# A change to a kernel

A Trainium2 kernel in raw Bass. Each change is traced through the code before it is run; then its result is given, and at the end why.

## The inputs

The reference program's inputs, by name, type and shape:

~~~text
x: float32 [50000, 64]
src: int32 [50000]
dst: int32 [50000]
edge_attr_64: float32 [50000, 64]
edge_type_2: int32 [50000]
L0_gnn_weight: float32 [64, 64]
L0_gnn_bias: float32 [64]
L1_gnn_W: float32 [128, 64]
L1_gnn_b: float32 [64]
L2_gnn_W_l: float32 [64, 256]
L2_gnn_b_l: float32 [256]
L2_gnn_W_r: float32 [64, 256]
L2_gnn_b_r: float32 [256]
L2_gnn_W_e: float32 [64, 256]
L2_gnn_att: float32 [4, 64]
L2_gnn_bias: float32 [64]
L2_gnn_gamma: float32 [64]
L2_gnn_beta: float32 [64]
L3_gnn_W0: float32 [2, 64, 64]
L3_gnn_Ws0: float32 [64, 64]
L3_gnn_b0: float32 [64]
L3_gnn_W1: float32 [2, 64, 64]
L3_gnn_Ws1: float32 [64, 64]
L3_gnn_b1: float32 [64]
L3_gnn_W2: float32 [2, 64, 64]
L3_gnn_Ws2: float32 [64, 64]
L3_gnn_b2: float32 [64]
~~~

## The kernel

This version passes the check below. Parts that the changes do not touch are left out, as marked.

~~~python
import concourse.bass as bass
from concourse import mybir
from contextlib import ExitStack
P = 128
F = 64
HEADS = 4
HF = HEADS * F
HS = 7
BODY = 2 * HS
NBLK = 4
NEG = -1.0e30
SKIP = 2 ** 20
WT = HS + 1
# ... lines 14 to 17 left out
BAND = 2
# ... lines 19 to 24 left out
def build_gnn(nc, a, out):
    f32, bf16, i32 = mybir.dt.float32, mybir.dt.bfloat16, mybir.dt.int32
    ALU, ACT, AX = mybir.AluOpType, mybir.ActivationFunctionType, mybir.AxisListType
    N = a["x"].shape[0]
# ... lines 29 to 33 left out
    NS = T // HS
# ... lines 35 to 60 left out
    gat_rows = scratch("gat_rows", (F, NP))
# ... lines 62 to 67 left out
    with ctx:
        sb = lambda name, shape, dt=f32: ctx.enter_context(nc.sbuf_tensor(name, shape, dt))
        sem = lambda name: ctx.enter_context(nc.semaphore(name))
        bank = [ctx.enter_context(nc.psum_tensor(f"bank{i}", [P, 512], f32)) for i in range(8)]
        ident = sb("ident", [P, P])
        x_sb = sb("x_sb", [P, T, F])
        early = sb("early", [P, 12 * T + 2 * (T + BODY)])
# ... lines 75 to 81 left out
        no_edge = sb("no_edge", [P, T])
# ... lines 83 to 93 left out
        o_col = sb("o_col", [F, 1]); bn_col = sb("bn_col", [F, 2])
# ... lines 95 to 232 left out
                def _(pool):
                    nc.gpsimd.iota(row_i[:, :], pattern=[[1, P]], base=0, channel_multiplier=0)
                    nc.gpsimd.iota(col_i[:, :], pattern=[[0, 1]], base=0, channel_multiplier=1)
                    nc.gpsimd.iota(iota_i[:, :], pattern=[[1, 256]], base=0, channel_multiplier=0).then_inc(iotas, 1)
# ... lines 237 to 1168 left out
        def segment_max(tag, windows):
            with nc.cleanup_on_exit(), ExitStack() as c, nc.Block() as block:
                tb = lambda name, shape, dt=f32: c.enter_context(nc.sbuf_tensor(tag + name, shape, dt))
                sm = lambda name: nc.alloc_semaphore(tag + name)
# ... lines 1173 to 1217 left out
                    def _(act):
                        act.wait_ge(x_ok, 1)
                        for h in range(HEADS):
                            ins = nc.scalar.activation(ex8[:, :, h], exps[:, h, :], ACT.Exp)
                        ins.then_inc(exp_ok, 1)
# ... lines 1223 to 1297 left out
        def attend(tag):
            with nc.cleanup_on_exit(), ExitStack() as c, nc.Block() as block:
                tb = lambda name, shape, dt=f32: c.enter_context(nc.sbuf_tensor(tag + name, shape, dt))
                sm = lambda name: nc.alloc_semaphore(tag + name)
# ... lines 1302 to 1329 left out
                def _(pool):
                    with nc.gpsimd.Fori(0, GI) as i:
                        for s in range(2):
                            pool.wait_ge(o_ok, 2 * i + s + 1)
                            pool.sem_inc(go, 1)
                            pool.dma_start(tiles(gat_out[bass.ds((i * BODY + s * HS) * P, HS * P), :]), o[:, s, :, :]).then_inc(st_s[s], 16)
                    for s in range(2):
                        pool.wait_ge(st_s[s], 16 * GI)
# ... lines 1338 to 1464 left out
        def variance(tag):
            with nc.cleanup_on_exit(), ExitStack() as c, nc.Block() as block:
                tb = lambda name, shape, dt=f32: c.enter_context(nc.sbuf_tensor(tag + name, shape, dt))
                sm = lambda name: nc.alloc_semaphore(tag + name)
                o = tb("o", [P, 2, HS, F]); dev = tb("dev", [P, 2, HS, F]); sq = tb("sq", [P, 2, HS, F]); var = tb("var", [P, 2, F])
                o_in = [sm(f"o_in{s}") for s in range(2)]
                dev_ok, sq_ok, summed, done, v_ok, sd_ok = (sm(n) for n in ("dev_ok", "sq_ok", "summed", "done", "v_ok", "sd_ok"))
                @block.sync
                def _(sp):
                    def body(i, first):
                        for s in range(2):
                            if not first:
                                sp.wait_ge(dev_ok, 2 * i + s - 1)
                            sp.dma_start(o[:, s, :, :], tiles(gat_out[bass.ds((i * BODY + s * HS) * P, HS * P), :])).then_inc(o_in[s], 16)
                    body(0, True)
                    with nc.sync.Fori(1, GI) as i:
                        body(i, False)
# ... lines 1482 to 1515 left out
                def _(pe):
                    nc.tensor.matmul(bank[7][:, 0:HS * F], zeros_w[:, 0:P], zeros_w[:, 0:HS * F], start=True, stop=False)
                    with nc.tensor.Fori(0, GI) as i:
                        for s in range(2):
                            pe.wait_ge(sq_ok, 2 * i + s + 1)
                            nc.tensor.matmul(bank[7][:, 0:HS * F], onesP[:, :], sq[:, s, :, :].rearrange("p t f -> p (t f)"), start=False, stop=False).then_inc(summed, 1)
                    nc.tensor.matmul(bank[7][:, 0:HS * F], zeros_w[:, 0:P], zeros_w[:, 0:HS * F], start=False, stop=True).then_inc(done, 1)
        def plan():
            with nc.cleanup_on_exit(), ExitStack() as c, nc.Block() as block:
                tb = lambda name, shape, dt=f32: c.enter_context(nc.sbuf_tensor("pl_" + name, shape, dt))
                sm = lambda name: nc.alloc_semaphore("pl_" + name)
# ... lines 1527 to 1529 left out
                early = tb("early", [P, NS]); late = tb("late", [P, NS]); mx = tb("mx", [P, 4]); ahead = tb("ahead", [P, NS])
# ... lines 1531 to 1534 left out
                def _(sp):
                    blk = lambda lo: dst_rows[lo:lo + NP].rearrange("(b r p) -> r b p", r=R, p=P)
                    for to, lo in ((key, 0), (nxt, 1)):
                        sp.dma_start(to[:, :].rearrange("r (b p) -> r b p", p=P), blk(lo)).then_inc(keys_in, 16)
                    sp.wait_ge(inv_sb, 1)
                    for k, to in enumerate((inv_row, upd_row)):
                        sp.dma_start(to.rearrange("(b r p) -> r b p", r=R, p=P), invr[:, k, :].rearrange("r (b p) -> r b p", p=P)).then_inc(inv_out, 16)
                    sp.wait_ge(inv_out, 32)
                @block.gpsimd
                def _(pool):
                    nc.gpsimd.iota(tile_i[:, 0, :], pattern=[[P, T]], base=0, channel_multiplier=0)
                    nc.gpsimd.iota(tile_i[:, 1, :].rearrange("p (n t) -> p n t", t=HS), pattern=[[0, NS], [P, HS]], base=0, channel_multiplier=0).then_inc(iotas, 1)
                @block.tensor
                def _(pe):
                    nc.tensor.matmul(bank[0][:, 0:T], onesP[:, :], cnt[:, :], start=True, stop=True).then_inc(tot_ok, 1)
                    pe.wait_ge(both_ok, 1)
                    for b in range(NBLK):
                        for k, of in enumerate((inv_cnt, both)):
                            ins = nc.tensor.transpose(bank[4 + k][0:R, b * P:(b + 1) * P], of[:, b * R:(b + 1) * R], ident[:, :])
                    ins.then_inc(inv_ok, 1)
                    pe.wait_ge(down_ok, 1)
                    nc.tensor.matmul(bank[1][:, 0:1], onesP[0:R, :], down[0:R, :], start=True, stop=True).then_inc(down_sum, 1)
# ... lines 1557 to 1622 left out
        def window_numbers():
            with nc.cleanup_on_exit(), ExitStack() as c, nc.Block() as block:
                tb = lambda name, shape, dt=f32: c.enter_context(nc.sbuf_tensor("wn_" + name, shape, dt))
                sm = lambda name: nc.alloc_semaphore("wn_" + name)
# ... lines 1627 to 1632 left out
                def _(sp):
                    for j, of in enumerate((dst_win, type_win)):
                        sp.dma_start(winr[:, j, :, :], of.rearrange("(g n p) -> n g p", g=NG, p=P)).then_inc(wins_in, 16)
                @block.gpsimd
                def _(pool):
                    nc.gpsimd.iota(tile_i[:, :], pattern=[[P, T]], base=0, channel_multiplier=0).then_inc(iotas, 1)
                @block.tensor
                def _(pe):
                    pe.wait_ge(wins_in, 32)
                    for j in range(2):
                        for g in range(NG):
                            ins = nc.tensor.transpose(bank[2 + j][:, g * GS * WT:(g + 1) * GS * WT], winr[:, j, g, :], ident[0:GS * WT, 0:GS * WT])
                    ins.then_inc(winT_ok, 1)
# ... lines 1646 to 1665 left out
                def _(dve):
                    nc.vector.memset(zero[:, :], 0.0).then_inc(ready, 1)
# ... lines 1668 to 1677 left out
        def normalise(dve, j, s, tl, xn, bs, ln, var_ok, sd_ok, ln_ok, conv, meanwhile=None):
# ... lines 1679 to 1701 left out
        def first_norm(tag):
            with nc.cleanup_on_exit(), ExitStack() as c, nc.Block() as block:
                tb = lambda name, shape, dt=f32: c.enter_context(nc.sbuf_tensor(tag + name, shape, dt))
                sm = lambda name: nc.alloc_semaphore(tag + name)
                SLOTS, ACT_TILES = 3, 5
                g = tb("g", [P, SLOTS, HS, F]); t_c = tb("t_c", [P, 2, HS - ACT_TILES, F])
                bs = tb("bs", [P, 2, HS, 6]); ln = tb("ln", [P, SLOTS, 8, HS])
                var_ok, sd_ok, ln_ok, g_ok, g2_ok, copied, copied2 = (sm(n) for n in ("var_ok", "sd_ok", "ln_ok", "g_ok", "g2_ok", "copied", "copied2"))
                stored = [sm(f"stored{r}") for r in range(SLOTS)]
                window = lambda ap, at: ap[bass.ds(at, WR)].rearrange("(q p) -> q p", p=P)
                @block.gpsimd
                def _(pool):
                    with nc.gpsimd.Fori(0, NS) as n:
                        begin = nc.gpsimd.value_load(starts[0:1, bass.ds(n, 1)], min_val=0, max_val=FRONT + NP)
                        pool.dma_start(window(type_win, n * WR), window(type_all, begin)).then_inc(copied2, 16)
                    pool.wait_ge(copied2, 16 * NS)
                @block.sync
                def _(sp):
                    with nc.sync.Fori(0, NS) as n:
                        begin = nc.sync.value_load(starts[0:1, bass.ds(n, 1)], min_val=0, max_val=FRONT + NP)
                        sp.dma_start(window(dst_win, n * WR), window(dst_all, begin)).then_inc(copied, 16)
                    sp.wait_ge(copied, 16 * NS)
# ... lines 1724 to 1786 left out
        def typed_layer(tag, table_in, table_out, k):
            with nc.cleanup_on_exit(), ExitStack() as c, nc.Block() as block:
                tb = lambda name, shape, dt=f32: c.enter_context(nc.sbuf_tensor(tag + name, shape, dt))
                sm = lambda name: nc.alloc_semaphore(tag + name)
                many = lambda name, n: [sm(f"{name}{r}") for r in range(n)]
                final = k == 2
                RING, DEEP = 4, 4
                rows = lambda lo, slots, per: early[:, lo:lo + slots * per * F].rearrange("p (s t f) -> p s t f", s=slots, f=F)
                assert RING * HS * F + DEEP * WT * F <= early.shape[1]
                ring, win = rows(0, RING, HS), rows(RING * HS * F, DEEP, WT)
                msg = tb("msg", [P, 2, WT, 2 * F])
                S = tb("S", [P, 2, BAND * HS, P])
                own = tb("own", [P, DEEP, HS + 1, F])
                Wpad = tb("Wpad", [2 * F, 2, F])
                PAIRS = (HS + 1) // 2
# ... lines 1802 to 1804 left out
                S_ok, msg_ok, agg_ok, aT_ok, prod, o_free, o_ok, h_ok, padded, w_in = (
                    sm(n) for n in ("S_ok", "msg_ok", "agg_ok", "aT_ok", "prod", "o_free", "o_ok", "h_ok", "padded", "w_in"))
                gathered, kept = many("gathered", RING), many("kept", RING)
                rows_in, own_in = many("rows_in", DEEP), many("own_in", DEEP)
                stored = many("stored", 2)
                real_tiles = lambda n: min(HS, -(-N // P) - n * HS)
                assert NS > DEEP and real_tiles(NS - 1) > 0
                CH = [(0, 4), (4, HS)]
# ... lines 1813 to 1816 left out
                def _(pool):
                    for n in range(NS):
                        if n >= RING:
                            pool.wait_ge(kept[n % RING], 16 * (n // RING))
                        for t in range(real_tiles(n)):
                            pool.indirect_dma_start(out=ring[:, n % RING, t, :], out_offset=None, in_=table_in,
                                                    in_offset=bass.IndirectOffsetOnAxis(ap=src_w[:, n * HS + t:n * HS + t + 1], axis=0)).then_inc(gathered[n % RING], 16)
# ... lines 1824 to 1847 left out
                def _(pe):
                    def sums(n):
# ... lines 1850 to 1855 left out
                        for b, (t0, t1) in enumerate(CH):
                            for t in range(t0, t1):
                                to = bank[2 * s + b][:, (t - t0) * P:(t - t0 + 1) * P]
# ... lines 1859 to 1863 left out
                    def products(n):
# ... lines 1865 to 1868 left out
                        for t in range(HS):
                            to = bank[6 + s][:, t * F:(t + 1) * F]
# ... lines 1871 to 1928 left out
                def _(dve):
# ... lines 1930 to 1936 left out
                    def matrices(n):
                        if n >= 2:
                            dve.wait_ge(agg_ok, n - 1)
                        v.tensor_tensor(S[:, n % 2, :, :], ids.unsqueeze(1).to_broadcast((P, BAND * HS, P)),
                                        edge_id[:, n * BAND * HS:(n + 1) * BAND * HS].unsqueeze(2).to_broadcast((P, BAND * HS, P)), ALU.is_equal).then_inc(S_ok, 1)
                    def relations(n):
                        v.tensor_copy(rel_ps(n), rel_w[:, :, n * WT:(n + 1) * WT])
                    def messages(n):
                        dve.wait_ge(rows_in[n % DEEP], 16 * (n // DEEP + 1))
                        if n >= 2:
                            dve.wait_ge(agg_ok, n - 1)
                        for r in range(2):
                            ins = v.tensor_tensor(msg[:, n % 2, :, r * F:(r + 1) * F], win[:, n % DEEP, :, :],
                                                  rel_ps(n)[:, r, :].unsqueeze(2).to_broadcast((P, WT, F)), ALU.mult)
                        ins.then_inc(msg_ok, 1)
                    def update(n):
                        s, tl = n % 2, slice(n * HS, (n + 1) * HS)
# ... lines 1954 to 1982 left out
        def norm_layer(tag, kind, table_in, table_out):
            with nc.cleanup_on_exit(), ExitStack() as c, nc.Block() as block:
                tb = lambda name, shape, dt=f32: c.enter_context(nc.sbuf_tensor(tag + name, shape, dt))
                sm = lambda name: nc.alloc_semaphore(tag + name)
                many = lambda name, n: [sm(f"{name}{r}") for r in range(n)]
                conv, sage = kind == "conv", kind == "sage"
                M = 2 * F if conv else F
                RING, DEEP = 3, 3
# ... lines 1991 to 1993 left out
                S = tb("S", [P, 2, BAND * HS, P])
                own = tb("own", [P, DEEP, HS, F]) if sage else None
# ... lines 1996 to 2000 left out
                S_ok, agg_ok, aT_ok, scaled, prod, o_free, x_ok, x_kept, var_ok, sd_ok, ln_ok, h_ok, copied = (
                    sm(n) for n in ("S_ok", "agg_ok", "aT_ok", "scaled", "prod", "o_free", "x_ok", "x_kept", "var_ok", "sd_ok", "ln_ok", "h_ok", "copied"))
                gathered, kept = many("gathered", RING), many("kept", RING)
                rows_in, own_in = many("rows_in", DEEP), many("own_in", DEEP)
                inv_in, loop_out, stored = many("inv_in", 2), many("loop_out", 2), many("stored", 2)
                real_tiles = lambda n: min(HS, -(-N // P) - n * HS)
                assert NS > DEEP and real_tiles(NS - 1) > 0
                CH = [(0, 4), (4, HS)]
# ... lines 2009 to 2011 left out
                def _(pool):
                    for n in range(NS):
                        if n >= RING:
                            pool.wait_ge(kept[n % RING], 16 * (n // RING))
                        for t in range(real_tiles(n)):
                            pool.indirect_dma_start(out=ring[:, n % RING, t, :], out_offset=None, in_=table_in,
                                                    in_offset=bass.IndirectOffsetOnAxis(ap=src_w[:, n * HS + t:n * HS + t + 1], axis=0)).then_inc(gathered[n % RING], 16)
# ... lines 2019 to 2039 left out
                def _(pe):
                    def sums(n):
# ... lines 2042 to 2048 left out
                        for b, (t0, t1) in enumerate(CH):
                            for t in range(t0, t1):
                                col = slice((t - t0) * P, (t - t0 + 1) * P)
                                to = bank[2 * s + b][0:M, col]
# ... lines 2053 to 2058 left out
                    def products(n):
# ... lines 2060 to 2065 left out
                        for t in range(HS):
                            to, rows = bank[6 + s][:, t * F:(t + 1) * F], aT[0:F if conv else 2 * F, s, t * P:(t + 1) * P]
# ... lines 2068 to 2076 left out
                def _(act):
# ... lines 2078 to 2129 left out
                    for s in range(2):
                        act.wait_ge(stored[s], 16 * GI)
# ... lines 2132 to 2134 left out
                def _(dve):
# ... lines 2136 to 2141 left out
                    def matrices(n):
                        if n >= 2:
                            dve.wait_ge(agg_ok, n - 1)
                        v.tensor_tensor(S[:, n % 2, :, :], ids.unsqueeze(1).to_broadcast((P, BAND * HS, P)),
                                        edge_id[:, n * BAND * HS:(n + 1) * BAND * HS].unsqueeze(2).to_broadcast((P, BAND * HS, P)), ALU.is_equal).then_inc(S_ok, 1)
                    def copied_sums(n):
                        s = n % 2
                        dve.wait_ge(inv_in[s], 16 * (n // 2 + 1))
                        dve.wait_ge(agg_ok, n + 1)
                        lo = F if conv else 0
# ... lines 2152 to 2159 left out
                        ins.then_inc(scaled, 1)
                    def update(n, meanwhile):
                        s, tl = n % 2, slice(n * HS, (n + 1) * HS)
# ... lines 2163 to 2169 left out
                        v.tensor_tensor(o[:, s, :, :], po, wide((norm if conv else send_root)[:, tl]), ALU.mult).then_inc(o_free, 1)
# ... lines 2171 to 2173 left out
                        if conv:
                            v.scalar_tensor_tensor(xn[:, s, :, :], o[:, s, :, :], 0.0, x_sb[:, tl, :], ALU.max, ALU.add).then_inc(x_ok, 1)
                        else:
                            v.tensor_tensor(xn[:, s, :, :], o[:, s, :, :], x_sb[:, tl, :], ALU.add).then_inc(x_ok, 1)
# ... lines 2178 to 2181 left out
                    for n in range(NS):
                        copied_sums(n)
                        ahead = (lambda: matrices(n + 2)) if n + 2 < NS else None
                        if n >= 1:
                            update(n - 1, ahead)
                        elif ahead is not None:
                            ahead()
                    update(NS - 1, None)
        def attention_weights():
            with nc.cleanup_on_exit(), ExitStack() as c, nc.Block() as block:
# ... lines 2192 to 2194 left out
                zeroed, loaded = nc.alloc_semaphore("aw_zeroed"), nc.alloc_semaphore("aw_loaded")
                n_loads = 11
                @block.sync
                def _(sp):
                    sp.wait_ge(zeroed, 1)
                    column = lambda v: v.rearrange("(f o) -> f o", o=1)
                    with nc.allow_non_contiguous_dma(reason="a few columns of weights"):
                        for h in range(HEADS):
                            sp.dma_start(attp[(h % 2) * F:(h % 2 + 1) * F, h // 2, h:h + 1], column(a["L2_gnn_att"][h])).then_inc(loaded, 16)
                        for j, name in enumerate(("L2_gnn_b_l", "L2_gnn_b_r")):
# ... lines 2205 to 2211 left out
                def _(dve):
# ... lines 2213 to 2215 left out
                    v.tensor_tensor(b_col[:, 0:2], halves[:, 0, :], halves[:, 1, :], ALU.add)
                    v.tensor_tensor(brb[:, :], brb[:, :], blb[:, :], ALU.add)
                    v.tensor_reduce(o_col[:, :], blc[:, 0:HEADS], AX.X, ALU.add)
                    v.drain()
                    v.tensor_copy(Wea[F:F + 1, :], brb[F:F + 1, :])
                    left = brb[0:3, :]
                    for k in range(3):
                        v.tensor_copy(part_b[:, k, :], left)
                        v.drain()
                        if k < 2:
                            v.tensor_tensor(rest[:, k, :], left, part_b[:, k, :], ALU.subtract)
                            v.drain()
                            left = rest[:, k, :]
                    v.tensor_scalar(b3_row[:, :], part_b[:, 0, :], ident[0:3, 0:1], None, ALU.mult)
                    for k in range(1, 3):
                        v.drain()
                        v.scalar_tensor_tensor(b3_row[:, :], part_b[:, k, :], ident[0:3, k:k + 1], b3_row[:, :], ALU.mult, ALU.add)
                    v.scalar_tensor_tensor(o_col[:, :], o_col[:, :], 1.0 / HEADS, blc[:, HEADS:], ALU.mult, ALU.add)
                    v.tensor_scalar(b_col[:, 2:4], b_col[:, 0:2], SLOPE, None, ALU.mult)
        def attention(tag):
            with nc.cleanup_on_exit(), ExitStack() as c, nc.Block() as block:
                tb = lambda name, shape, dt=f32: c.enter_context(nc.sbuf_tensor(tag + name, shape, dt))
                sm = lambda name: nc.alloc_semaphore(tag + name)
# ... lines 2239 to 2245 stand in the diff
                    for k in shape[1:]:
                        n *= k
                    lo, taken[0] = taken[0], taken[0] + n
                    view = buf[0:shape[0], lo:taken[0]]
# ... lines 2250 to 2290 stand in the diff
                        if n >= 2:
                            store(n - 2)
                        if n + 2 < NS:
# ... lines 2294 to 2353 stand in the diff
                def _(act):
                    A = nc.scalar
# ... lines 2356 to 2393 stand in the diff
                @block.vector
                def _(dve):
                    v = nc.vector
# ... lines 2397 to 2477 stand in the diff
                    v.reciprocal(mv[:, 3:4], mv[:, 2:3])
                    v.drain()
                    v.tensor_tensor(bn_col[:, 0:1], bn_col[:, 0:1], mv[:, 3:4], ALU.mult)
                    v.drain()
                    v.tensor_tensor(mv[:, 2:3], mv[:, 0:1], bn_col[:, 0:1], ALU.mult)
                    v.drain()
                    v.tensor_tensor(bn_col[:, 1:2], bn_col[:, 1:2], mv[:, 2:3], ALU.subtract)
        def batch_norm(tag):
            with nc.cleanup_on_exit(), ExitStack() as c, nc.Block() as block:
                tb = lambda name, shape, dt=f32: c.enter_context(nc.sbuf_tensor(tag + name, shape, dt))
                sm = lambda name: nc.alloc_semaphore(tag + name)
                SLOTS, ACT_TILES = 3, HS - 2
                many = lambda name: [sm(f"{name}{r}") for r in range(SLOTS)]
                oT = tb("oT", [F + 1, SLOTS, HS * P]); turn = tb("turn", [F, F + 1]); turn_w = tb("turn_w", [F + 1, F])
                h = tb("h", [P, SLOTS, HS, F]); t_c = tb("t_c", [P, 2, HS - ACT_TILES, F])
                bs = tb("bs", [P, 2, HS, 6]); ln = tb("ln", [P, SLOTS, 8, HS])
                w_made, w_ps, w_ok, turned, x_ok, var_ok, sd_ok, ln_ok, h_ok, h2_ok = (
                    sm(n) for n in ("w_made", "w_ps", "w_ok", "turned", "x_ok", "var_ok", "sd_ok", "ln_ok", "h_ok", "h2_ok"))
                loaded, stored = many("loaded"), many("stored")
                nodes_of = lambda n: slice(n * HS * P, (n + 1) * HS * P)
                @block.sync
                def _(sp):
                    for n in range(NS):
                        if n >= SLOTS:
                            sp.wait_ge(turned, n - SLOTS + 1)
                        sp.dma_start(oT[0:F, n % SLOTS, :], gat_rows[:, nodes_of(n)]).then_inc(loaded[n % SLOTS], 16)
                @block.tensor
                def _(pe):
                    pe.wait_ge(w_made, 1)
                    nc.tensor.matmul(bank[4][0:F + 1, 0:F], turn[:, :], ident[0:F, 0:F], start=True, stop=True).then_inc(w_ps, 1)
                    pe.wait_ge(w_ok, 1)
                    for n in range(NS):
# ... lines 2510 to 2512 left out
                        for t in range(HS):
                            ins = nc.tensor.matmul(bank[n % 4][:, t * F:(t + 1) * F], oT[:, n % SLOTS, t * P:(t + 1) * P], turn_w[:, :], start=True, stop=True)
                        ins.then_inc(turned, 1)
                @block.gpsimd
                def _(pool):
                    g = nc.gpsimd
                    for n in range(NS):
                        s, k = n % SLOTS, HS - ACT_TILES
                        wide = lambda r: ln[:, s, r, ACT_TILES:HS].unsqueeze(2).to_broadcast((P, k, F))
                        pool.wait_ge(ln_ok, n + 1)
                        if n >= SLOTS:
                            pool.wait_ge(stored[s], 16 * (n // SLOTS))
                        g.tensor_tensor(t_c[:, n % 2, :, :], x_sb[:, n * HS + ACT_TILES:(n + 1) * HS, :], wide(7), ALU.subtract)
# ... lines 2526 to 2528 left out
                        g.tensor_scalar(h[:, s, ACT_TILES:HS, :], t_c[:, n % 2, :, :], 0.0, None, ALU.max).then_inc(h2_ok, 1)
                @block.scalar
                def _(act):
                    A = nc.scalar
                    def root(n):
                        act.wait_ge(var_ok, n + 1)
                        A.activation(ln[:, n % SLOTS, 4, :], ln[:, n % SLOTS, 3, :], ACT.Sqrt, bias=eps[:, 0:1], scale=1.0 / F).then_inc(sd_ok, 1)
                    def rows(n):
                        s = n % SLOTS
                        act.wait_ge(ln_ok, n + 1)
                        if n >= SLOTS:
                            act.wait_ge(stored[s], 16 * (n // SLOTS))
# ... lines 2541 to 2543 left out
                    def store(n):
# ... lines 2545 to 2547 left out
                        act.dma_start(tiles(node_g[nodes_of(n), :]), h[:, s, :, :]).then_inc(stored[s], 16)
# ... lines 2549 to 2556 left out
                    for r in range(SLOTS):
                        act.wait_ge(stored[r], 16 * len(range(r, NS, SLOTS)))
                @block.vector
                def _(dve):
# ... lines 2561 to 2569 left out
                    def variances(n):
                        s, tl = n % 2, slice(n * HS, (n + 1) * HS)
                        dve.wait_ge(turned, n + 1)
                        v.scalar_tensor_tensor(x_sb[:, tl, :], bank[n % 4][:, 0:HS * F].rearrange("p (t f) -> p t f", t=HS), 0.0, x_sb[:, tl, :], ALU.max, ALU.add).then_inc(x_ok, 1)
# ... lines 2574 to 2587 left out
                        v.scalar_tensor_tensor(L(n, 3), L(n, 1), F / 4.0, L(n, 3), ALU.mult, ALU.add).then_inc(var_ok, 1)
# ... lines 2589 to 2632 left out
def kernel(**inputs):
# ... lines 2634 to 2645 left out
    turned = np.zeros((F, rows), np.float32)
# ... lines 2647 to 2651 left out
~~~

## The check

Each version is built for the chip and then run in the instruction-level simulator with its race detector on. The run must end, and the outputs must be finite and agree with the reference within bounds. A version can fail by a data race, a semaphore race, a deadlock, NaN or inf, wrong values, a read of memory that it has not written, or a refusal by the build. The simulator fills memory that was never written with NaN and refuses most reads of bytes that still belong to an earlier tile.

## Change 1, to the kernel above

~~~diff
--- before.py
+++ after.py
@@ -2239,7 +2239,7 @@
                 two = lambda name: [sm(f"{name}{s}") for s in range(2)]
                 E8 = 2 * HEADS
                 MW = HF + E8
-                ACT_TILES = 4
+                OWN_ACT, MSG_DVE = 3, 5
                 taken = [0]
                 def carve(buf, shape):
                     n = 1
@@ -2250,41 +2250,48 @@
                     names = "abcd"[0:len(shape) - 1]
                     return view.rearrange(f"p ({' '.join(names)}) -> p {' '.join(names)}", **dict(zip(names, shape[1:])))
                 M = carve(early, [P, 2, WT, MW]); own = carve(early, [P, 2, HS, F])
-                small = carve(early, [P, HS, E8]); me = carve(early, [P, HS, HEADS]); mm = carve(early, [P, HS, HEADS])
+                me = carve(early, [P, HS, HEADS]); mm = carve(early, [P, HS, HEADS])
                 den = carve(early, [P, 2, HS, HEADS]); d = carve(early, [P, 2, HS, HEADS]); cc = carve(early, [P, 2, HS, HEADS])
                 win = lent(alpha, 2 * WT * F, lambda shape: tb("win", shape))
                 S = tb("S", [P, 2, BAND * HS, P])
-                mine = tb("mine", [P, HS, HEADS, F]); agg = tb("agg", [P, 2, HS, HEADS, F])
-                aggT = tb("aggT", [P, 2, HS * P]); oT = tb("oT", [F, HS * P])
-                stats = tb("stats", [F, 2 * NS, 6]); mv = tb("mv", [F, 4])
+                agg = tb("agg", [P, 2, HS, MW]); mine = tb("mine", [P, HS, HEADS, F])
+                HALF = HS * P // 2
+                aggT = tb("aggT", [P, 2, HS * P]); oT = tb("oT", [P, 2, HALF]); shift = tb("shift", [P, 1])
+                stats = tb("stats", [P, 2 * NS, 6]); mv = tb("mv", [F, 4])
                 win_in, ex_in, own_in = two("win_in"), two("ex_in"), two("own_in")
-                (S_ok, M_ok, small_ok, small_read, d_ok, e_ok, c_ok, mine_ok, sums_ok, scaled, aT_made, aT_read, out_made, o_ok, stat_ok, stored, var_ok, sd_ok) = (
-                    sm(n) for n in ("S_ok", "M_ok", "small_ok", "small_read", "d_ok", "e_ok", "c_ok", "mine_ok", "sums_ok", "scaled", "aT_made", "aT_read", "out_made",
-                                    "o_ok", "stat_ok", "stored", "var_ok", "sd_ok"))
+                (shift_in, S_ok, M_ok, M2_ok, sums_ok, taken_ok, d_ok, e_ok, c_ok, mine_ok, mine2_ok, agg_ok, aT_made, aT_read, out_made, o_ok, stat_ok, stored, turned_stats, var_ok, sd_ok) = (
+                    sm(n) for n in ("shift_in", "S_ok", "M_ok", "M2_ok", "sums_ok", "taken_ok", "d_ok", "e_ok", "c_ok", "mine_ok", "mine2_ok", "agg_ok", "aT_made", "aT_read", "out_made",
+                                    "o_ok", "stat_ok", "stored", "turned_stats", "var_ok", "sd_ok"))
                 CH = [(0, 4), (4, HS)]
-                PAIRS = [(t, min(t + 2, HS)) for t in range(0, HS, 2)]
-                NB = len(PAIRS)
                 TURNS = [(0, 0, 4), (0, 1, 5), (1, 0, 6), (1, 1, 4)]
-                small_ps = bank[7][:, 0:HS * E8].rearrange("p (t c) -> p t c", c=E8)
-                assert N > (NS - 1) * HS * P
+                SPLIT_AT = 4
+                last_half = N - (NS - 1) * HS * P - HALF
+                assert 0 < last_half <= HALF
+                heads = lambda ap: ap.rearrange("p t (h f) -> p t h f", h=HEADS)
                 @block.sync
                 def _(sp):
+                    for half in range(2):
+                        sp.dma_start(shift[half * F:(half + 1) * F, :], o_col[:, :]).then_inc(shift_in, 16)
                     def load(n):
                         s = n % 2
                         begin = nc.sync.value_load(starts[0:1, n:n + 1], min_val=0, max_val=FRONT + NP)
                         at = slice(n * HS * P, (n + 1) * HS * P)
                         if n >= 2:
                             sp.wait_ge(M_ok, n - 1)
+                            sp.wait_ge(M2_ok, n - 1)
                         sp.dma_start(win[:, s, :, :], tiles(edge_all[bass.ds(begin, WR), :])).then_inc(win_in[s], 16)
                         if n >= 2:
-                            sp.wait_ge(sums_ok, NB * (n - 1))
+                            sp.wait_ge(sums_ok, HS * (n - 1))
                         sp.dma_start(M[:, s, :, HF:MW], tiles(exp_all[bass.ds(begin, WR), :])).then_inc(ex_in[s], 16)
                         if n >= 2:
-                            sp.wait_ge(scaled, NB * (n - 1))
+                            sp.wait_ge(mine_ok, n - 1)
+                            sp.wait_ge(mine2_ok, n - 1)
                         sp.dma_start(own[:, s, :, :], tiles(node_g[at, :])).then_inc(own_in[s], 16)
                     def store(n):
-                        sp.wait_ge(o_ok, 2 * n + 2)
-                        sp.dma_start(gat_rows[:, n * HS * P:(n + 1) * HS * P], oT[:, :]).then_inc(stored, 16)
+                        sp.wait_ge(o_ok, n + 1)
+                        for half in range(2):
+                            lo = n * HS * P + half * HALF
+                            sp.dma_start(gat_rows[:, lo:lo + HALF], oT[half * F:(half + 1) * F, n % 2, :]).then_inc(stored, 16)
                     load(0)
                     load(1)
                     for n in range(NS):
@@ -2294,60 +2301,74 @@
                             load(n + 2)
                     store(NS - 2)
                     store(NS - 1)
-                    sp.wait_ge(stored, 16 * NS)
+                    sp.wait_ge(stat_ok, NS)
+                    sp.dma_start(stats[0:F, NS:2 * NS, :], stats[F:2 * F, 0:NS, :]).then_inc(turned_stats, 16)
+                    sp.wait_ge(stored, 32 * NS)
+                @block.gpsimd
+                def _(pool):
+                    g = nc.gpsimd
+                    def messages(n):
+                        s = n % 2
+                        pool.wait_ge(win_in[s], 16 * (n // 2 + 1))
+                        pool.wait_ge(ex_in[s], 16 * (n // 2 + 1))
+                        k = WT - MSG_DVE
+                        g.tensor_tensor(heads(M[:, s, MSG_DVE:WT, 0:HF]), win[:, s, MSG_DVE:WT, :].unsqueeze(2).to_broadcast((P, k, HEADS, F)),
+                                        M[:, s, MSG_DVE:WT, HF:HF + HEADS].unsqueeze(3).to_broadcast((P, k, HEADS, F)), ALU.mult).then_inc(M2_ok, 1)
+                    def own_edges(n):
+                        s, k = n % 2, HS - OWN_ACT
+                        pool.wait_ge(c_ok, n + 1)
+                        pool.wait_ge(own_in[s], 16 * (n // 2 + 1))
+                        g.tensor_tensor(mine[:, OWN_ACT:HS, :, :], own[:, s, OWN_ACT:HS, :].unsqueeze(2).to_broadcast((P, k, HEADS, F)),
+                                        cc[:, 1, OWN_ACT:HS, :].unsqueeze(3).to_broadcast((P, k, HEADS, F)), ALU.mult).then_inc(mine2_ok, 1)
+                    messages(0)
+                    messages(1)
+                    for n in range(NS):
+                        own_edges(n)
+                        if n + 2 < NS:
+                            messages(n + 2)
                 @block.tensor
                 def _(pe):
-                    def small_sums(n):
+                    def sums(n, t0, t1):
                         s = n % 2
-                        pe.wait_ge(S_ok, n + 1)
-                        pe.wait_ge(ex_in[s], 16 * (n // 2 + 1))
-                        if n >= 1:
-                            pe.wait_ge(small_read, n)
-                        for t in range(HS):
+                        if t0 == 0:
+                            pe.wait_ge(S_ok, n + 1)
+                            pe.wait_ge(M_ok, n + 1)
+                            pe.wait_ge(M2_ok, n + 1)
+                        for t in range(t0, t1):
+                            g = n * HS + t
+                            if g >= 4:
+                                pe.wait_ge(taken_ok, g - 3)
                             for q in range(BAND):
-                                ins = nc.tensor.matmul(small_ps[:, t, :], S[:, s, BAND * t + q, :], M[:, s, t + q, HF:MW], start=(q == 0), stop=(q == BAND - 1))
-                        ins.then_inc(small_ok, 1)
-                    def sums(n):
-                        s = n % 2
-                        pe.wait_ge(M_ok, n + 1)
-                        for b, (t0, t1) in enumerate(PAIRS):
-                            if n >= 1:
-                                pe.wait_ge(scaled, NB * (n - 1) + b + 1)
-                            for t in range(t0, t1):
-                                for q in range(BAND):
-                                    ins = nc.tensor.matmul(bank[b][:, (t - t0) * HF:(t - t0 + 1) * HF], S[:, s, BAND * t + q, :], M[:, s, t + q, 0:HF],
-                                                           start=(q == 0), stop=(q == BAND - 1))
+                                ins = nc.tensor.matmul(bank[g % 4][:, 0:MW], S[:, s, BAND * t + q, :], M[:, s, t + q, :], start=(q == 0), stop=(q == BAND - 1))
                             ins.then_inc(sums_ok, 1)
                     def turns(n):
                         s = n % 2
-                        pe.wait_ge(scaled, NB * (n + 1))
+                        pe.wait_ge(agg_ok, n + 1)
                         for k, (b, q, to) in enumerate(TURNS):
                             if k == 3:
                                 pe.wait_ge(aT_read, 4 * n + 1)
-                            elif n >= 1:
-                                if k == 0:
-                                    pe.wait_ge(aT_read, 4 * n)
-                                else:
-                                    pe.wait_ge(o_ok, 2 * (n - 1) + k)
+                            elif n >= 1 and k == 0:
+                                pe.wait_ge(aT_read, 4 * n)
                             t0, t1 = CH[b]
                             for t in range(t0, t1):
-                                ins = nc.tensor.transpose(bank[to][:, (t - t0) * P:(t - t0 + 1) * P], agg[:, s, t, 2 * q:2 * q + 2, :].rearrange("p h f -> p (h f)"), ident[:, :])
+                                ins = nc.tensor.transpose(bank[to][:, (t - t0) * P:(t - t0 + 1) * P], agg[:, s, t, q * P:(q + 1) * P], ident[:, :])
                             ins.then_inc(aT_made, 1)
                     def outputs(n):
-                        for b, (t0, t1) in enumerate(CH):
-                            pe.wait_ge(aT_read, 4 * n + 2 * b + 2)
-                            for q in range(2):
-                                ins = nc.tensor.matmul(bank[5 + b][0:F, 0:(t1 - t0) * P], Wst[:, q, :], aggT[:, q, t0 * P:t1 * P], start=(q == 0), stop=(q == 1))
-                            ins.then_inc(out_made, 1)
-                    small_sums(0)
+                        pe.wait_ge(aT_read, 4 * n + 4)
+                        if n >= 1:
+                            pe.wait_ge(o_ok, n)
+                        for q in range(2):
+                            for half in range(2):
+                                ins = nc.tensor.matmul(bank[7][half * F:(half + 1) * F, 0:HALF], Wst[:, q, :], aggT[:, q, half * HALF:(half + 1) * HALF], start=(q == 0), stop=(q == 1))
+                        ins.then_inc(out_made, 1)
                     for n in range(NS):
-                        sums(n)
+                        sums(n, 0, SPLIT_AT)
+                        if n >= 2:
+                            outputs(n - 2)
+                        sums(n, SPLIT_AT, HS)
                         if n >= 1:
                             turns(n - 1)
-                        if n + 1 < NS:
-                            small_sums(n + 1)
-                        if n >= 1:
-                            outputs(n - 1)
+                    outputs(NS - 2)
                     turns(NS - 1)
                     outputs(NS - 1)
                 @block.scalar
@@ -2356,38 +2377,57 @@
                     def exps(n):
                         act.wait_ge(d_ok, n + 1)
                         A.activation(d[:, :, :, :], d[:, :, :, :], ACT.Exp).then_inc(e_ok, 1)
-                    def own_edges(n):
+                    def take(n, t0, t1):
                         s = n % 2
-                        act.wait_ge(c_ok, n + 1)
-                        act.wait_ge(own_in[s], 16 * (n // 2 + 1))
-                        for t in range(ACT_TILES):
+                        if n >= 2 and t0 == 0:
+                            act.wait_ge(aT_made, 4 * (n - 1))
+                        for t in range(t0, t1):
+                            g = n * HS + t
+                            act.wait_ge(sums_ok, g + 1)
+                            A.copy(agg[:, s, t, :], bank[g % 4][:, 0:MW]).then_inc(taken_ok, 1)
+                    def own_edges(n, t0, t1):
+                        s = n % 2
+                        if t0 == 0:
+                            act.wait_ge(c_ok, n + 1)
+                            act.wait_ge(own_in[s], 16 * (n // 2 + 1))
+                        for t in range(t0, t1):
                             for h in range(HEADS):
                                 ins = A.activation(mine[:, t, h, :], own[:, s, t, :], ACT.Copy, scale=cc[:, 1, t, h:h + 1])
-                        ins.then_inc(mine_ok, 1)
-                    def turned(n):
-                        for k, (b, q, to) in enumerate(TURNS):
+                        if t1 == OWN_ACT:
+                            ins.then_inc(mine_ok, 1)
+                    def turned(n, k0, k1):
+                        for k, (b, q, to) in list(enumerate(TURNS))[k0:k1]:
                             t0, t1 = CH[b]
                             act.wait_ge(aT_made, 4 * n + k + 1)
                             if n >= 1 and k == 0:
-                                act.wait_ge(out_made, 2 * n)
+                                act.wait_ge(out_made, n)
                             A.copy(aggT[:, q, t0 * P:t1 * P], bank[to][:, 0:(t1 - t0) * P]).then_inc(aT_read, 1)
                     def outputs(n):
+                        if n >= 2:
+                            act.wait_ge(stored, 32 * (n - 1))
+                            act.wait_ge(stat_ok, n - 1)
+                        act.wait_ge(out_made, n + 1)
+                        A.activation(oT[:, n % 2, :], bank[7][:, 0:HALF], ACT.Identity, bias=shift[:, 0:1], scale=1.0 / HEADS).then_inc(o_ok, 1)
+                    act.wait_ge(shift_in, 32)
+                    for n in range(NS):
+                        take(n, 0, 2)
                         if n >= 1:
-                            act.wait_ge(stored, 16 * n)
-                            act.wait_ge(stat_ok, n)
-                        for b, (t0, t1) in enumerate(CH):
-                            act.wait_ge(out_made, 2 * n + b + 1)
-                            A.activation(oT[:, t0 * P:t1 * P], bank[5 + b][0:F, 0:(t1 - t0) * P], ACT.Identity, bias=o_col[:, 0:1], scale=1.0 / HEADS).then_inc(o_ok, 1)
-                    exps(0)
-                    for n in range(NS):
-                        own_edges(n)
+                            own_edges(n - 1, 0, 1)
+                        take(n, 2, SPLIT_AT)
                         if n >= 1:
-                            turned(n - 1)
-                        if n + 1 < NS:
-                            exps(n + 1)
+                            own_edges(n - 1, 1, OWN_ACT)
+                        if n >= 2:
+                            outputs(n - 2)
+                        take(n, SPLIT_AT, HS)
                         if n >= 1:
-                            outputs(n - 1)
-                    turned(NS - 1)
+                            turned(n - 1, 0, 2)
+                        exps(n)
+                        if n >= 1:
+                            turned(n - 1, 2, 4)
+                    own_edges(NS - 1, 0, 1)
+                    own_edges(NS - 1, 1, OWN_ACT)
+                    outputs(NS - 2)
+                    turned(NS - 1, 0, 4)
                     outputs(NS - 1)
                     act.wait_ge(var_ok, 1)
                     A.activation(mv[:, 2:3], mv[:, 1:2], ACT.Sqrt, bias=eps[0:F, 0:1]).then_inc(sd_ok, 1)
@@ -2397,81 +2437,73 @@
                     def matrices(n):
                         s = n % 2
                         if n >= 2:
-                            dve.wait_ge(sums_ok, NB * (n - 1))
+                            dve.wait_ge(sums_ok, HS * (n - 1))
                         v.tensor_tensor(S[:, s, :, :], node_id[:, :].unsqueeze(1).to_broadcast((P, BAND * HS, P)),
                                         edge_id[:, n * BAND * HS:(n + 1) * BAND * HS].unsqueeze(2).to_broadcast((P, BAND * HS, P)), ALU.is_equal).then_inc(S_ok, 1)
                     def messages(n):
                         s = n % 2
                         dve.wait_ge(win_in[s], 16 * (n // 2 + 1))
                         dve.wait_ge(ex_in[s], 16 * (n // 2 + 1))
-                        v.tensor_tensor(M[:, s, :, 0:HF].rearrange("p t (h f) -> p t h f", h=HEADS), win[:, s, :, :].unsqueeze(2).to_broadcast((P, WT, HEADS, F)),
-                                        M[:, s, :, HF:HF + HEADS].unsqueeze(3).to_broadcast((P, WT, HEADS, F)), ALU.mult).then_inc(M_ok, 1)
+                        v.tensor_tensor(heads(M[:, s, 0:MSG_DVE, 0:HF]), win[:, s, 0:MSG_DVE, :].unsqueeze(2).to_broadcast((P, MSG_DVE, HEADS, F)),
+                                        M[:, s, 0:MSG_DVE, HF:HF + HEADS].unsqueeze(3).to_broadcast((P, MSG_DVE, HEADS, F)), ALU.mult).then_inc(M_ok, 1)
                     def differences(n):
-                        tl = slice(n * HS, (n + 1) * HS)
-                        dve.wait_ge(small_ok, n + 1)
-                        v.tensor_copy(small[:, :, :], small_ps).then_inc(small_read, 1)
-                        v.drain()
-                        v.tensor_tensor(me[:, :, :], small[:, :, HEADS:E8], no_edge[:, tl].unsqueeze(2).to_broadcast((P, HS, HEADS)), ALU.add)
+                        s, tl = n % 2, slice(n * HS, (n + 1) * HS)
+                        dve.wait_ge(taken_ok, HS * (n + 1))
+                        v.tensor_tensor(me[:, :, :], agg[:, s, :, HF + HEADS:MW], no_edge[:, tl].unsqueeze(2).to_broadcast((P, HS, HEADS)), ALU.add)
                         v.drain()
                         v.tensor_tensor(mm[:, :, :], me[:, :, :], amax[:, tl, :], ALU.max)
                         v.drain()
                         v.tensor_tensor(d[:, 0, :, :], me[:, :, :], mm[:, :, :], ALU.subtract)
                         v.tensor_tensor(d[:, 1, :, :], amax[:, tl, :], mm[:, :, :], ALU.subtract).then_inc(d_ok, 1)
                     def weights(n):
+                        s = n % 2
                         dve.wait_ge(e_ok, n + 1)
-                        v.tensor_tensor(den[:, 0, :, :], small[:, :, 0:HEADS], d[:, 0, :, :], ALU.mult)
+                        v.tensor_tensor(den[:, 0, :, :], agg[:, s, :, HF:HF + HEADS], d[:, 0, :, :], ALU.mult)
                         v.drain()
                         v.scalar_tensor_tensor(den[:, 1, :, :], den[:, 0, :, :], SM_EPS, d[:, 1, :, :], ALU.add, ALU.add)
                         v.drain()
                         v.reciprocal(den[:, 0, :, :], den[:, 1, :, :])
                         v.drain()
                         v.tensor_tensor(cc[:, :, :, :], d[:, :, :, :], den[:, 0:1, :, :].to_broadcast((P, 2, HS, HEADS)), ALU.mult).then_inc(c_ok, 1)
+                        v.drain()
                     def moments(n):
-                        width = N - n * HS * P if n == NS - 1 else HS * P
-                        half = HS * P // 2
-                        dve.wait_ge(o_ok, 2 * n + 2)
-                        for k in range(2):
-                            lo, hi = k * half, min((k + 1) * half, width)
-                            if hi > lo:
-                                v.bn_stats(stats[:, 2 * n + k, :], oT[:, lo:hi])
+                        dve.wait_ge(o_ok, n + 1)
+                        if n < NS - 1:
+                            v.bn_stats(stats[:, n, :], oT[:, n % 2, :])
+                        else:
+                            v.bn_stats(stats[0:F, n, :], oT[0:F, n % 2, :])
+                            v.bn_stats(stats[F:2 * F, n, :], oT[F:2 * F, n % 2, 0:last_half])
                         v.drain()
                         v.sem_inc(stat_ok, 1)
                     def scale(n):
                         s = n % 2
-                        dve.wait_ge(own_in[s], 16 * (n // 2 + 1))
-                        k = HS - ACT_TILES
-                        v.tensor_tensor(mine[:, ACT_TILES:HS, :, :], own[:, s, ACT_TILES:HS, :].unsqueeze(2).to_broadcast((P, k, HEADS, F)),
-                                        cc[:, 1, ACT_TILES:HS, :].unsqueeze(3).to_broadcast((P, k, HEADS, F)), ALU.mult)
+                        v.tensor_tensor(heads(agg[:, s, :, 0:HF]), heads(agg[:, s, :, 0:HF]), cc[:, 0, :, :].unsqueeze(3).to_broadcast((P, HS, HEADS, F)), ALU.mult)
+                    def add(n):
+                        s = n % 2
+                        v.drain()
                         dve.wait_ge(mine_ok, n + 1)
-                        if n >= 2:
-                            dve.wait_ge(aT_made, 4 * (n - 1))
-                        v.drain()
-                        for b, (t0, t1) in enumerate(PAIRS):
-                            dve.wait_ge(sums_ok, NB * n + b + 1)
-                            for t in range(t0, t1):
-                                for h in range(HEADS):
-                                    lo = (t - t0) * HF + h * F
-                                    ins = v.scalar_tensor_tensor(agg[:, s, t, h, :], bank[b][:, lo:lo + F], cc[:, 0, t, h:h + 1], mine[:, t, h, :], ALU.mult, ALU.add)
-                            ins.then_inc(scaled, 1)
+                        v.tensor_tensor(heads(agg[:, s, 0:OWN_ACT, 0:HF]), heads(agg[:, s, 0:OWN_ACT, 0:HF]), mine[:, 0:OWN_ACT, :, :], ALU.add)
+                        dve.wait_ge(mine2_ok, n + 1)
+                        v.tensor_tensor(heads(agg[:, s, OWN_ACT:HS, 0:HF]), heads(agg[:, s, OWN_ACT:HS, 0:HF]), mine[:, OWN_ACT:HS, :, :], ALU.add).then_inc(agg_ok, 1)
                     matrices(0)
                     messages(0)
-                    differences(0)
-                    weights(0)
+                    matrices(1)
+                    messages(1)
                     for n in range(NS):
-                        if n + 1 < NS:
-                            matrices(n + 1)
-                            messages(n + 1)
+                        differences(n)
+                        if n + 2 < NS:
+                            matrices(n + 2)
+                        weights(n)
+                        scale(n)
+                        if n + 2 < NS:
+                            messages(n + 2)
+                        add(n)
                         if n >= 2:
                             moments(n - 2)
-                        v.drain()
-                        scale(n)
-                        if n + 1 < NS:
-                            differences(n + 1)
-                            weights(n + 1)
                     moments(NS - 2)
                     moments(NS - 1)
-                    used = 2 * NS if N - (NS - 1) * HS * P > HS * P // 2 else 2 * NS - 1
-                    v.bn_aggr(mv[:, 0:2], stats[:, 0:used, :].rearrange("p k c -> p (k c)"))
+                    dve.wait_ge(turned_stats, 16)
+                    v.bn_aggr(mv[:, 0:2], stats[0:F, :, :].rearrange("p k c -> p (k c)"))
                     v.drain()
                     v.sem_inc(var_ok, 1)
                     dve.wait_ge(sd_ok, 1)
~~~

### Trace

1. Hunks in order.
 - Constants: `ACT_TILES` goes; `OWN_ACT, MSG_DVE = 3, 5` arrive.
 - Buffers: `small` goes; `agg` becomes [P,2,HS,MW]; `oT` becomes [P,2,HALF]; `shift` is new; `stats` spans P partitions.
 - Semaphores: added are `shift_in`, `M2_ok`, `taken_ok`, `mine2_ok`, `agg_ok` and `turned_stats`; `small_ok`, `small_read` and `scaled` go.
 - SP: shift loads, new load waits, `store` as two DMAs on `stored`, and a stats move.
 - Pool: a new block with a share of messages and own edges.
 - PE: sums go to `bank[g % 4]`, turns to banks 4, 5, 6, 4, and outputs to bank 7.
 - ACT: `take` evacuates the sums; the `outputs` waits change.
 - DVE: differences, weights, scale and add work on `agg`; moments work on halves.

2. Shapes and space. MW = 256+8 = 264, which is 1056 B and fits a 2 KiB bank. HALF = 448 columns is 1792 B. `agg` grows by 2·7·8·4 = 448 B, `oT` holds 896 floats per partition as before, and `shift` is small. The `early` carve loses `small`. Growth is small, so no sum is needed. Whether `assert 0 < last_half <= HALF` holds depends on N and NS, and the line that sets T is left out.

3. Does bank 7 lose a partial sum? The order is q0/half0, q0/half1, q1/half0, q1/half1. The second `start=True` writes partitions 64 to 127. The Trainium skill says the clearing covers the bank only on the 32-partition quadrants written, so half 0, in quadrants 0 and 1, keeps its bits. Reuse is closed by `pe.wait_ge(o_ok, n)`.

4. Sum banks. Tile g=4 reuses bank 0 and waits `taken_ok` 1, which is the copy of tile 0; g=7 waits 4, the copy of tile 3. DVE no longer touches PSUM in this loop. Bank 4 is written at k=0 and k=3; `aT_read, 4 * n + 1` closes the second write, and `aT_read, 4 * n` closes the next trip.

5. Do Pool and DVE messages overrun M or win? For n=2, the load of win waits `M_ok` 1 and `M2_ok` 1, so both readers of slot 0 have finished. The ex load then waits `sums_ok` 7, so PE has read the slot. Both writers wait `ex_in[0]` 32, so M is free too. Tiles 0..4 and 5..7 are disjoint.

6. `mine` has one buffer. `own_edges(n)` on ACT and Pool waits `c_ok` n+1. `weights(n)` follows `add(n-1)` on DVE with drains between, so the old reads are over. `cc` is rewritten by `weights(n+1)` only after `add(n)` took `mine_ok` and `mine2_ok` n+1.

7. `agg`: `take(2)` waits `aT_made` 4, that is, all of `turns(0)`. Those turns waited `agg_ok` 1, which follows every DVE read and write of slot 0. `scale` writes columns 0:HF after the drain that ends `weights`, and `add` starts with another drain. Every tile of agg is in place because differences waited `taken_ok` 7(n+1).

8. Is there a cycle? Take a middle trip, n=4.
 - ACT: `take(4,0,2)`, `own_edges(3)` needing `c_ok` 4, then `outputs(2)`, the last takes, `turned(3,0,2)`, `exps(4)`.
 - PE runs `outputs(2)` between its two sum parts. It needs `aT_read` 12, done in ACT trip 3, and `o_ok` 2, also from trip 3.
 - `turns(3)` needs `agg_ok` 4, from `add(3)` on DVE. That needs `messages(5)` first, hence `load(5)` at SP trip 3, whose predecessors (`store(1)`, and `load(4)` with `mine_ok` 3) come from ACT trip 3.
 - `exps(4)` needs `differences(4)`, which needs only the takes of window 4 and earlier DVE work.
 No cycle appears. At the tail `outputs(NS-1)` needs `store(NS-3)` and `moments(NS-3)`, both before it.

9. `oT` and `stored`. The old code had one buffer and `act.wait_ge(stored, 16 * n)`. At that moment only n stores could have been issued, so reaching the count meant all of them. The new code has two slots but still one semaphore: `sp.dma_start(gat_rows[:, lo:lo + HALF], ...).then_inc(stored, 16)`, twice per window. The waiter is `act.wait_ge(stored, 32 * (n - 1))`.

 Take n=2: ACT must know that window 0 has left slot 0, and waits for 32. Can `store(1)` already be in flight? It is issued after `sp.wait_ge(o_ok, n + 1)` with n=1, so after `o_ok` 2. ACT raises that count in `outputs(1)` during trip 3, and `outputs(2)` comes in trip 4. Nothing makes `store(1)` wait for the ACT wait at n=2, or for the completion of `store(0)`. Between the two stores, SP only runs `load(4)`, which has no `stored` wait.

10. So at that wait as many as four DMAs, 64 in all, may count towards 32. The 32 may be made of 16 from one half of window 0 and 16 from window 1, or of engine-wise parts. The Trainium skill describes exactly this case: two DMAs in flight sharing a semaphore let a count pass before the earlier one has landed. It also says sharing an issuing engine gives no completion order. The other half of window 0 could then still be reading slot 0 while the activation rewrites it.

11. Does another wait close it? `act.wait_ge(stat_ok, n - 1)` orders DVE's read of the slot. `outputs(1)` has no `stored` wait at all. At n=3 the wait is 64, with windows 1 and 2 both able to be in flight, so the gap recurs. `load(4)` waits on compute counts (`M_ok`, `M2_ok`, `sums_ok`, `mine_ok`, `mine2_ok`), none of which derives from a store. The suspicion stands: increments from a later window can meet this wait.

12. Other shared DMA semaphores. `shift_in` is waited for its full 32 with only two DMAs. `win_in`, `ex_in` and `own_in` are per slot, and the next DMA of a slot follows consumers that took the earlier wait. `turned_stats` has one DMA, after `stat_ok` NS. The closing `stored, 32 * NS` counts every store. Only the `stored` wait in `outputs` is loose.

13. `bn_aggr` reads stats[0:F] in full: entries 0..NS-1 from DVE and NS..2NS-1 from the move, waited by `turned_stats` 16. All are written.

14. Ranking: the semaphore fault is in the order structure itself from n=2 on, with no schedule needed to expose it to an order-based detector. The overwrite of `oT` behind it is a possible consequence, dependent on timing. The unprinted T leaves a small chance of an assertion at build. The forecast is a semaphore race on `stored`.

Verdict before the run: it fails with a semaphore race (chance of passing: 8 in 100).

### Result

The version failed with a semaphore race.

~~~text
SemaphoreRace: Activation (I-38186) waits for semaphore $123 fastored >= 1696, which can be met by SP (I-32761) (incremented it to 1680), SP (I-32762) (incremented it to 1696) and also by SP (I-32764) (incremented it to 1712), SP (I-32765) (incremented it to 1728): on hardware the wait may pass after either.
~~~

## Trying a fix

Steps 9 to 11 found this. Activation's 1696 is `32 * (n - 1)` at n=54; SP's 1680 and 1696 belong to window 52, its 1712 and 1728 to window 53, unordered against that wait. Each `oT` slot needs its own store semaphore, waited at `32 * (n // 2)`.

~~~diff
--- before.py
+++ after.py
@@ -2259,8 +2259,8 @@
                 aggT = tb("aggT", [P, 2, HS * P]); oT = tb("oT", [P, 2, HALF]); shift = tb("shift", [P, 1])
                 stats = tb("stats", [P, 2 * NS, 6]); mv = tb("mv", [F, 4])
-                win_in, ex_in, own_in = two("win_in"), two("ex_in"), two("own_in")
-                (shift_in, S_ok, M_ok, M2_ok, sums_ok, taken_ok, d_ok, e_ok, c_ok, mine_ok, mine2_ok, agg_ok, aT_made, aT_read, out_made, o_ok, stat_ok, stored, turned_stats, var_ok, sd_ok) = (
+                win_in, ex_in, own_in, stored = two("win_in"), two("ex_in"), two("own_in"), two("stored")
+                (shift_in, S_ok, M_ok, M2_ok, sums_ok, taken_ok, d_ok, e_ok, c_ok, mine_ok, mine2_ok, agg_ok, aT_made, aT_read, out_made, o_ok, stat_ok, turned_stats, var_ok, sd_ok) = (
                     sm(n) for n in ("shift_in", "S_ok", "M_ok", "M2_ok", "sums_ok", "taken_ok", "d_ok", "e_ok", "c_ok", "mine_ok", "mine2_ok", "agg_ok", "aT_made", "aT_read", "out_made",
-                                    "o_ok", "stat_ok", "stored", "turned_stats", "var_ok", "sd_ok"))
+                                    "o_ok", "stat_ok", "turned_stats", "var_ok", "sd_ok"))
                 CH = [(0, 4), (4, HS)]
                 TURNS = [(0, 0, 4), (0, 1, 5), (1, 0, 6), (1, 1, 4)]
@@ -2292,5 +2292,5 @@
                         for half in range(2):
                             lo = n * HS * P + half * HALF
-                            sp.dma_start(gat_rows[:, lo:lo + HALF], oT[half * F:(half + 1) * F, n % 2, :]).then_inc(stored, 16)
+                            sp.dma_start(gat_rows[:, lo:lo + HALF], oT[half * F:(half + 1) * F, n % 2, :]).then_inc(stored[n % 2], 16)
                     load(0)
                     load(1)
@@ -2304,5 +2304,6 @@
                     sp.wait_ge(stat_ok, NS)
                     sp.dma_start(stats[0:F, NS:2 * NS, :], stats[F:2 * F, 0:NS, :]).then_inc(turned_stats, 16)
-                    sp.wait_ge(stored, 32 * NS)
+                    for s in range(2):
+                        sp.wait_ge(stored[s], 32 * len(range(s, NS, 2)))
                 @block.gpsimd
                 def _(pool):
@@ -2405,5 +2406,5 @@
                     def outputs(n):
                         if n >= 2:
-                            act.wait_ge(stored, 32 * (n - 1))
+                            act.wait_ge(stored[n % 2], 32 * (n // 2))
                             act.wait_ge(stat_ok, n - 1)
                         act.wait_ge(out_made, n + 1)
~~~

Before `outputs(n)`, exactly `n // 2` windows of its slot have been stored, two DMAs each, so `32 * (n // 2)` demands them all. The next store of that slot needs `o_ok` n+1, raised after the wait. The closing waits cover odd and even NS. One semaphore is added and no store moves, so no new cycle arises. The remaining risk is a second fault in the large rewrite that this report hid. Chance of passing: 88 in 100.

The patched version passed the check.

The pass confirms that one store semaphore per `oT` slot removes the reported race; the patched version was not run on a chip. The patch cures the fault: each wait now counts stores of its own slot only. It gives up nothing of the change: both slots, the half stores and their overlap stay, for one more semaphore. The closing waits rest on the same count; no run tested them alone.

## Why change 1 failed

The message shows the rule: an increment that a wait for at least a count does not count, and that could meet the wait in place of those that it counts, must be ordered after that wait, or after the increments that the wait counts. Window 53's increments are ordered after neither. Before the change, each store had to land before the single `oT` was rewritten. A chip could be harmed: by the Trainium skill's DMA page, two DMAs in flight on one semaphore can fill the count early, so the activation could overwrite `oT` while a store reads it (not run).

The trace in hindsight. The forecast before the run was right. Steps 9 to 11 decided it. Steps 11 and 14 claim more than the run shows: step 11 has the gap recur at n=3 and step 14 puts the fault "from n=2 on", but the message names only the wait at n=54. Steps 9 to 11 also did not weigh one chain. At n=2, ACT reaches its wait after `turned(2)`, which needs `agg_ok` 3, hence `messages(4)`, hence the `win` and `exp` rows of `load(4)`, which SP issued after `store(0)`. Whether the detector lets that chain close the earlier trips is not shown. SP ids 32762 and 32764 leave one id between the two stores, so no load likely stood there. Step 2 left `assert 0 < last_half <= HALF` open; that the patched version, with the same assertion, built and ran settles it.

To carry over. When a one-slot buffer that DMAs drain becomes two slots, check for each wait whether a store that it does not count can raise its semaphore before the wait has passed and before the counted stores have landed. If so, order that store, or give each slot its own semaphore and recount the waits.
